# A change to a kernel

A Trainium2 kernel in raw Bass. Each change is traced through the code before it is run; then its result is given, and at the end why.

## The inputs

The reference program's inputs, by name, type and shape:

~~~text
x: float32 [3125, 128]
src: int32 [103125]
dst: int32 [103125]
edge_attr_16: float32 [103125, 16]
edge_weight: float32 [103125]
L0_gnn_W_enc: float32 [128, 128]
L0_gnn_b_enc: float32 [128]
L0_gnn_bn_gamma: float32 [128]
L0_gnn_bn_beta: float32 [128]
L0_gnn_bn_mean: float32 [128]
L0_gnn_bn_var: float32 [128]
L0_gnn_W1: float32 [128, 128]
L0_gnn_b1: float32 [128]
L0_gnn_W2: float32 [128, 128]
L0_gnn_b2: float32 [128]
L1_gnn_W_neigh: float32 [128, 128]
L1_gnn_W_self: float32 [128, 128]
L1_gnn_b_self: float32 [128]
L2_gnn_weights: float32 [5, 128, 128]
L2_gnn_biases: float32 [5, 128]
L2_gnn_edge_ws: float32 [5, 128, 16]
L2_gnn_edge_bs: float32 [5, 128]
L3_gnn_W: float32 [128, 128]
L3_gnn_edge_w: float32 [16, 128]
L3_gnn_b: float32 [128]
~~~

## The kernel

This version passes the check below. Parts that the changes do not touch are left out, as marked.

~~~python
from contextlib import ExitStack
import concourse.bass as bass
from concourse import mybir
import numpy as np
F32 = mybir.dt.float32
BF16 = mybir.dt.bfloat16
FP8 = mybir.dt.float8e4
I32 = mybir.dt.int32
ALU = mybir.AluOpType
ACT = mybir.ActivationFunctionType
AX = mybir.AxisListType
P = 128
N = 3125
NT = -(-N // P)
NP = NT * P
# ... lines 16 to 18 left out
ET = EC + 1
ELAST = E - P * EC
EK = 16
EPS = 1e-5
SLOTS = 64
ROWS = E // SLOTS + 2
# ... lines 25 to 31 stand in the diff
NGRP = ((PAIRS - 1) * P + CLAST) // CG
NBAT = NGRP * CG // CB
U = 8
NU = -(-ET // U)
# ... lines 36 to 45 left out
GT = 5
NG = NT // GT
DUMP = NP
# ... lines 49 to 60 stand in the diff
def dense_items():
    out = []
    for st, who in (("enc", "act"), ("gcn1", "act"), ("gcn2", "dve"), ("self", "dve")):
        out += [(st, c, w, who) for c, w in CHUNKS]
    out += [("neigh", 2 * q, min(2, NT - 2 * q), "dve") for q in range(PAIRS)]
    for l in range(5):
        out += [(f"edge{l}", c, w, "act" if l < 4 else "dve") for c, w in CHUNKS]
    out += [("last", c, w, "act") for c, w in CHUNKS]
    return out
def quick_program(nc, a, out, verdict, sems):
    with ExitStack() as ctx:
        def sb(name, shape, dt=F32):
# ... lines 73 to 80 stand in the diff
        T = sb("T", [P, NT, P])
        T3 = sb("T3", [P, NT, 3, P], BF16)
        PTc = sb("PTc", [P, 2, CH * P])
        W = sb("W", [P, 11, P])
        WEDGE = sb("WEDGE", [EK + 3, 5, P])
        big = sb("big", [P, 4 * NT * P])
        hot_low = sb("hot_low", [P, 2, CB * P], BF16)
        hot_high = sb("hot_high", [P, 2, 4, CB * NT], BF16)
        iota_b = sb("iota_b", [P, P], BF16)
# ... lines 90 to 93 left out
        deg = sb("deg", [P, 10, NT])
# ... lines 95 to 99 left out
        flags = sb("flags", [P, 9])
        idx = sb("idx", [P, 3, U], I32)
        deg_b = sb("deg_b", [P, NT], BF16)
        zero_b = sb("zero_b", [1, 512], BF16)
        ones_b = sb("ones_b", [P, 1], BF16)
        root = sb("root", [P, 2, NT])
        DEG_IN, DEG_OUT1, DIS, DIS2, INV, DISSQ, DIS2SQ, SQ, SQ2, IN1 = range(10)
# ... lines 107 to 112 left out
        WRAW = big[:, 3800:4056].rearrange("p (b f) -> p b f", b=2)
        EWR = big[:, 4056:4136].rearrange("p (l k) -> p l k", l=5)
        rows = big[:, 4500:4500 + 4 * P].rearrange("p (r f) -> p r f", r=4)
        dst_p = big[:, 5050:5050 + ET].bitcast(I32)
        dst_n = big[:, 5860:5860 + ET].bitcast(I32)
        not_less = big[:, 6670:6670 + ET]
        count_row = big[0:1, 7500:7500 + NP]
# ... lines 120 to 125 stand in the diff
        high_e = big[:, 3648:3648 + NU * U // 2].bitcast(BF16)
        picked = big[:, 4060:4060 + 2 * U * NT].rearrange("p (c j) -> p c j", j=NT)
        flat = T3[:, :, :, :].rearrange("p a b c -> p (a b c)")[:, 0:5 * 2 * PAIRS * SLOTS].rearrange(
            "p (k j s) -> p k j s", k=5, j=2 * PAIRS)
# ... lines 130 to 134 left out
        lists = big[:, 0:5 * COLS // 2].bitcast(BF16).rearrange("p (k m) -> p k m", k=5)
# ... lines 136 to 140 left out
        scratch = big[:, 7700:7700 + NP].bitcast(BF16).rearrange("p (b n) -> p b n", b=2)
        AW = big[:, :].rearrange("p (b j c) -> p b j c", b=4, j=NT)
        AUG = big[0:EK + 3, 0:NP]
# ... lines 144 to 151 left out
        ps = ctx.enter_context(nc.psum_tensor("quick_ps", [P, 8, 512], F32))
# ... lines 153 to 155 left out
        roots_d = nc.dram_tensor("quick_roots", [3, NP], F32).ap()
# ... lines 157 to 173 left out
        root_asked = sem("root_asked")
# ... lines 175 to 185 left out
        low_ready = sem("low_ready")
        high_ready = sem("high_ready")
        hot_ready = sem("hot_ready")
# ... lines 189 to 196 stand in the diff
        sq_in = sem("sq_in")
        dis_out = sem("dis_out")
        low_row_ready = sem("low_row_ready")
# ... lines 200 to 205 stand in the diff
        row_in = sem("row_in")
        p_ready = sem("p_ready")
        pt_ready = sem("pt_ready")
# ... lines 209 to 243 left out
        first_item, item_count, place = {}, {}, []
# ... lines 245 to 266 left out
        def _(sp):
# ... lines 268 to 304 left out
            for col, d in ((0, src_d), (2 * SLOTS, w_d)):
# ... lines 306 to 309 left out
                load(rows_d[n_full:n_full + 1, col:col + rest], tail, table_in)
                load(rows_d[n_full - 1:n_full, col + SLOTS:col + SLOTS + rest], tail, table_in)
            sp.wait_ge(sq_out, 1)
            sp.dma_start(roots_d[0:1, :].rearrange("o (j p) -> p (o j)", p=P), deg[:, SQ, :],
                         allow_slow_non_contiguous=True).then_inc(sq_in, 16)
            sp.wait_ge(sq_in, 16)
# ... lines 316 to 331 stand in the diff
                for r in range(4):
                    sp.wait_ge(low_made, i * 4 + (r + 1))
# ... lines 334 to 339 stand in the diff
            sp.wait_ge(row_in, 32)
            sp.dma_start(AUG[EK + 1:EK + 3, :], roots_d[1:3, :]).then_inc(aug_rows, 16)
            sp.dma_start(b3_row, a["L3_gnn_b"].rearrange("(o d) -> o d", o=1).broadcast_to([P, P])).then_inc(aug_rows, 16)
# ... lines 343 to 370 left out
            sp.dma_start(out[0:(NT - 1) * P, :].rearrange("(j p) f -> p j f", p=P),
                         X[:, 0:NT - 1, :]).then_inc(stored, 16)
            sp.dma_start(out[(NT - 1) * P:N, :], X[0:NLAST, NT - 1, :]).then_inc(stored, 16)
            sp.wait_ge(stored, 32)
        def wide(ap, n):
            return ap.unsqueeze(2).broadcast_to([ap.shape[0], ap.shape[1], n])
# ... lines 377 to 387 left out
        def _(pool):
# ... lines 389 to 400 left out
            pool.wait_ge(xw_out, 16 * item_count["last"])
# ... lines 402 to 411 left out
        def _(v):
            n = [0]
            def link(ins, wait=True):
                n[0] += 1
                ins.then_inc(dve_done, 1)
                if wait:
                    v.wait_ge(dve_done, n[0])
            tt, ts = v.tensor_tensor, v.tensor_scalar
# ... lines 420 to 486 left out
            v.sem_inc(root_asked, 1)
# ... lines 488 to 517 left out
            v.wait_ge(z_free_act, tiles_done_act("enc"))
# ... lines 519 to 522 left out
            spread = iota.unsqueeze(1).broadcast_to([P, NT, P])
# ... lines 524 to 528 left out
            one, two = M2[:, :, 0:SLOTS], M2[:, :, SLOTS:2 * SLOTS]
# ... lines 530 to 540 left out
            link(v.tensor_copy(flat[:, 2, 0:NT, :], one))
            link(tt(two, one, flat[:, 2, 0:NT, :], ALU.subtract))
            link(v.tensor_copy(flat[:, 3, 0:NT, :], two))
            link(tt(flat[:, 4, 0:NT, :], two, flat[:, 3, 0:NT, :], ALU.subtract))
            v.sem_inc(flat_ready, 1)
            def low_hot(b, m, lists, n_c):
# ... lines 547 to 576 stand in the diff
                base = SPLITS.index(st) * NSG
                def rest(g):
                    v.wait_ge(hi_ready, base + g + 1)
                    sl = GROUPS[g]
                    tt(T[:, sl, :], T[:, sl, :], T3[:, sl, 0, :], ALU.subtract).then_inc(r_ready, 1)
                def last(g):
                    v.wait_ge(mid_ready, base + g + 1)
                    sl = GROUPS[g]
                    tt(T3[:, sl, 2, :], T[:, sl, :], T3[:, sl, 1, :], ALU.subtract).then_inc(t3_ready, 1)
                for g in range(NSG):
                    rest(g)
                    if g:
                        last(g - 1)
                last(NSG - 1)
            def take(st, scale, tiles=None):
                for k in range(first_item[st], first_item[st] + item_count[st]):
                    if tiles is not None and k != tiles:
                        continue
                    c, w = items[k][1:3]
                    v.wait_ge(z_ready, k + 1)
                    for i in range(w):
                        ins = v.scalar_tensor_tensor(out=X[:, c + i, :], in0=z_bank(k)[:, i * P:(i + 1) * P],
                                                     scalar=deg[:, scale, c + i:c + i + 1], in1=X[:, c + i, :],
                                                     op0=ALU.mult, op1=ALU.add)
                    ins.then_inc(z_free_dve, 1)
                    v.wait_ge(*z_taken(k))
                    stats_of(c, w)
            def low_unit(u):
                v.wait_ge(low_got[u % 4], 16 * (u // 4 + 1))
                if u > 1:
                    v.wait_ge(looked, u - 1)
                ts(hot_low[:, u % 2, :], low_in[:, u % 4, :], own_row, None, ALU.is_equal).then_inc(low_made, 1)
            def high_pair(b):
                w = min(2 * U, NU * U - 2 * U * b)
                link(tt(hot_high[:, b % 2, 0:2, :].rearrange("p a (c j) -> p (a c) j", j=NT)[:, 0:w, :],
                        iota_b[:, 0:NT].unsqueeze(1).broadcast_to([P, w, NT]),
                        wide(high_e[:, 2 * U * b:2 * U * b + w], NT), ALU.is_equal), False)
                return n[0]
            made = [0]
            def look_pair(b):
                w = min(2 * U, NU * U - 2 * U * b)
                for u in range(2 * b + 2, min(2 * b + 4, NU)):
                    low_unit(u)
                v.wait_ge(looked, min(2 * b + 2, NU))
                v.wait_ge(dve_done, made[0])
                link(tt(picked[:, 0:w, :], ps[:, 4 + b % 4, 0:w * NT].rearrange("p (c j) -> p c j", j=NT),
                        hot_high[:, b % 2, 0:2, :].rearrange("p a (c j) -> p (a c) j", j=NT)[:, 0:w, :], ALU.mult), False)
                v.sem_inc(look_taken, 1)
                done = n[0]
                if 2 * b + 2 < NU:
                    made[0] = high_pair(b + 1)
                v.wait_ge(dve_done, done)
                link(v.tensor_reduce(dis_e[:, 2 * U * b:2 * U * b + w], picked[:, 0:w, :], AX.X, ALU.add))
# ... lines 630 to 637 left out
            def norm(out_t):
                v.wait_ge(dve_done, n[0])
                link(ts(root[:, 0, 0:NT], mv[:, :, 1], EPS, None, ALU.add))
                v.sem_inc(root_asked, 1)
                roots[0] += 1
                v.wait_ge(root_done, roots[0])
                link(v.reciprocal(sd[:, 0, :], root[:, 1, 0:NT]))
# ... lines 645 to 675 stand in the diff
            norm(T)
            v.sem_inc(x_ready, 1)
            for k in range(first_item["self"], first_item["self"] + item_count["self"]):
                c, w = items[k][1:3]
                v.wait_ge(z_ready, k + 1)
                tt(X[:, c:c + w, :], z_bank(k)[:, 0:w * P].rearrange("p (t f) -> p t f", t=w), T[:, c:c + w, :],
                   ALU.add).then_inc(z_free_dve, 1)
# ... lines 683 to 695 stand in the diff
                        tt(hot_high[:, b, 1:4, :].rearrange("p k (c j) -> p k c j", c=CB),
                           hot_high[:, b, 0:1, :].rearrange("p k (c j) -> p k c j", c=CB).broadcast_to([P, 3, CB, NT]),
                           wlists[:, 2:5, bass.ds(m, CB)].unsqueeze(3).broadcast_to([P, 3, CB, NT]),
                           ALU.mult).then_inc(hot_ready, 1)
                if q > 1:
                    take("neigh", INV, first_item["neigh"] + q - 2)
# ... lines 702 to 711 left out
            def attr_unit(u, r, k, got_n):
                v.wait_ge(ea_in[r], got_n)
                v.wait_ge(unit_used, k)
                tt(eas[:, r, :, 0:EK], ea_u[:, r, :, :], wide(dis_e[:, bass.ds(u * U, U)], EK), ALU.mult).then_inc(ea_taken, 1)
# ... lines 716 to 744 left out
            v.wait_ge(pt_ready, NI)
# ... lines 746 to 749 left out
            def product_unit(u, r, k, k2, got_n, more=True):
# ... lines 751 to 753 left out
                if more:
                    v.tensor_copy(idx[:, r, :], src_e[:, bass.ds((u + 3) * U, U)]).then_inc(idx_ready, 1)
                for h in range(2):
                    v.wait_ge(e_ready, k2 + h)
                    sl = G[:, r, 4 * h:4 * h + 4, :]
                    tt(sl, sl, ps[:, 7, :].rearrange("p (t f) -> p t f", t=4), ALU.mult).then_inc(msg_ready, 1)
# ... lines 760 to 781 left out
        def _(act):
            def root_of():
                roots[0] += 1
                act.wait_ge(root_asked, roots[0])
                if roots[0] == 1:
                    act.activation(root_bn[:, 1, :], root_bn[:, 0, :], ACT.Sqrt)
                act.activation(root[:, 1, :], root[:, 0, :], ACT.Sqrt).then_inc(root_done, 1)
            def move(k):
# ... lines 790 to 793 left out
                act.copy(PTc[:, place[k] % 2, 0:w], p_bank(k)[:, 0:w]).then_inc(pt_ready, 1)
            def take(k):
                st, c, w, _ = items[k]
                act.wait_ge(z_ready, k + 1)
                scale = {"gcn1": DISSQ}.get(st, DIS2SQ)
                if st in ("enc", "last"):
                    ins = act.activation(T[:, c:c + w, :].rearrange("p t f -> p (t f)"), z_bank(k)[:, 0:w * P],
                                         ACT.Relu if st == "enc" else ACT.Copy)
                    ins.then_inc(z_free_act, 1)
                else:
                    for i in range(w):
                        ins = act.activation(T[:, c + i, :], z_bank(k)[:, i * P:(i + 1) * P], ACT.Relu,
                                             scale=deg[:, scale, c + i:c + i + 1])
                    ins.then_inc(z_free_act, 1)
            def stage(st, extra=None):
                ks = range(first_item[st], first_item[st] + item_count[st])
                for k in ks:
                    move(k)
                    if items[k][3] == "act" and k > ks[0]:
                        take(k - 1)
                    if extra:
                        extra(k - ks[0])
                if items[ks[-1]][3] == "act":
                    take(ks[-1])
            def split(st):
                base = SPLITS.index(st) * NSG
                src_st = SOURCE[st]
                if src_st == "enc":
                    act.wait_ge(x_ready, 1)
                    act.wait_ge(turn_taken, 10)
                elif src_st == "neigh":
                    act.wait_ge(x_ready, 3)
                else:
                    act.wait_ge(*z_taken(first_item[src_st] + item_count[src_st] - 1))
                for g in range(NSG):
                    sl = GROUPS[g]
                    act.copy(T3[:, sl, 0, :], T[:, sl, :]).then_inc(hi_ready, 1)
                    if g:
                        mid(base, g - 1)
                mid(base, NSG - 1)
            def mid(base, g):
                sl = GROUPS[g]
                act.wait_ge(r_ready, base + g + 1)
                act.copy(T3[:, sl, 1, :], T[:, sl, :]).then_inc(mid_ready, 1)
            roots = [0]
            act.sem_inc(grp_free, 2)
            root_of()
            stage("enc")
            act.wait_ge(low_row_out, 16)
            for m in range(10):
                k, half = m // 2, m % 2
                w = (8 if half == 0 else PAIRS - 8) * P
# ... lines 846 to 856 stand in the diff
                lows[0] += 1
                act.activation(minus_low[:, 0:ca * COLS // CB].rearrange("p (m c) -> p m c", c=ca), theirs, ACT.Copy,
                               scale=-1.0).then_inc(lows_ready, 1)
                act.wait_ge(lows_ready, lows[0])
            def low_hots(k, b, m, ca):
                act.wait_ge(hot_used, k + 1)
                act.wait_ge(low_ready, k + 1)
                for c in range(ca):
                    ins = act.activation(squares[:, c * P:(c + 1) * P], iota_b[:, :], ACT.Square,
                                         bias=minus_low[:, bass.ds(m * ca + c, 1)])
                ins.then_inc(squared, 1)
                act.wait_ge(squared, k + 1)
                act.activation(hot_low[:, b, (CB - ca) * P:], squares[:, 0:ca * P], ACT.Relu, bias=ones[:, 0:1],
# ... lines 870 to 896 stand in the diff
            root_of()
            stage("self")
            act.wait_ge(wl_in, 16)
            k0 = first_item["neigh"]
            act.wait_ge(z_ready, k0)
            def sums_out(q, par, w):
                act.wait_ge(p_ready, q + (k0 + 1))
                act.wait_ge(z_ready, q + (k0 - 1))
                act.copy(PTc[:, par, 0:w * P], p_bank(k0 + par)[:, 0:w * P]).then_inc(pt_ready, 1)
            def pair_out(q, par, follow, last=False):
                n_g = CLAST // CG if last else P // CG
                for g in range(n_g):
                    if follow and g == n_g - 1:
                        sums_out(q - 1, 1 - par, 2)
# ... lines 911 to 922 stand in the diff
                pair_out(i * 2 + 2, 0, True)
            pair_out(PAIRS - 2, 1, True)
            pair_out(PAIRS - 1, 0, True, last=True)
            sums_out(PAIRS - 1, 0, NT - 2 * (PAIRS - 1))
            root_of()
# ... lines 928 to 932 left out
            def turn_unit(r, k):
                act.wait_ge(et_ready, k)
                act.copy(ea_t[:, r, :], ps[:, 7, 0:P]).then_inc(et_in, 1)
# ... lines 936 to 940 left out
            root_of()
        @block.tensor
        def _(pe):
# ... lines 944 to 949 stand in the diff
                return mm(ps[:, b, :], zero_b[0:1, 0:P], zero_b[0:1, :], start=True, stop=False, skip_group_check=True)
            def by_bank(unit):
                for b in range(-(-NU // UB)):
                    m = min(UB, NU - b * UB)
                    with pe.Fori(0, m // 3) as i:
# ... lines 955 to 987 left out
            mm(ps[:, 4, 64:64 + NT], ones, deg[:, DEG_IN, :], start=True, stop=True).then_inc(ptr_ready, 1)
            def product(k):
                st, c, w, _ = items[k]
                pe.wait_ge(pt_ready, k + 1)
# ... lines 992 to 995 left out
                for i in range(w):
                    to = z_bank(k)[:, i * P:(i + 1) * P]
# ... lines 998 to 1011 left out
            def buffers_free(k):
                if before(k) is not None:
                    pe.wait_ge(pt_ready, before(k) + 1)
            def turn(k, src):
                _, c, w, _ = items[k]
                buffers_free(k)
                for i in range(w):
# ... lines 1019 to 1024 stand in the diff
                    at = (u % 2 * U + t) * NT
                    ins = mm(ps[:, 4 + u // 2 % 4, at:at + NT], hot_low[:, u % 2, t * P:(t + 1) * P], deg_b[:, :],
                             start=True, stop=True)
                ins.then_inc(looked, 1)
            def spread(k, looks=None):
                st, c, w, _ = items[k]
                buffers_free(k)
                for j in range(NT):
                    if place[k] == 0:
                        for g, tiles in enumerate(GROUPS):
                            if tiles.start == j:
                                pe.wait_ge(t3_ready, SPLITS.index(st) * NSG + g + 1)
# ... lines 1037 to 1044 stand in the diff
                for k in ks:
                    fill(k)
                    if k > ks[0]:
                        product(k - 1)
                product(ks[-1])
            stage("enc", lambda k: turn(k, X))
# ... lines 1051 to 1061 left out
            def group(g, b0, first, parts):
                pe.wait_ge(grp_free, first)
                for b in range(2):
                    pe.wait_ge(hot_ready, b0 + b)
                    pe.wait_ge(low_ready, b0 + b + 1)
                    for c in range(CB):
                        at = (b * CB + c) * NT
                        for h in range(2):
                            sl = slice(h * SLOTS, (h + 1) * SLOTS)
                            for n_p, part in enumerate(parts):
# ... lines 1072 to 1098 stand in the diff
            def neigh(par, w, js):
                for j in js:
                    for i in range(w):
                        ins = mm(p_bank(k0 + par)[:, i * P:(i + 1) * P], T[:, j, :], AW[:, 2 * par + i, j, :],
# ... lines 1103 to 1109 stand in the diff
                pe.wait_ge(pt_ready, q + (k0 + 1))
                pe.wait_ge(z_free_dve, q + (z_taken(k0 - 1)[1] - 1))
                for i in range(w):
                    ins = mm(z_bank(k0 + par)[:, i * P:(i + 1) * P], PTc[:, par, i * P:(i + 1) * P], W[:, 3, :],
                             start=True, stop=True)
                ins.then_inc(z_ready, 1)
# ... lines 1116 to 1122 stand in the diff
                        upto = -(-NT * (g + 1) // (n_g - 1))
                        ins = neigh(1 - par, 2, range(done, upto))
                        done = upto
                        if upto == NT:
# ... lines 1127 to 1129 left out
            pe.wait_ge(pt_ready, k0)
# ... lines 1131 to 1135 left out
            pair_groups(PAIRS - 2, 1, True)
            pair_groups(PAIRS - 1, 0, True, CLAST // CG)
            w_last = NT - 2 * (PAIRS - 1)
            neigh_start(PAIRS - 1, 0, last=True)
# ... lines 1140 to 1146 stand in the diff
                pe.wait_ge(eas_ready, u + 1)
                for t in range(U):
                    ins = mm(ps[0:EK + 1, b, bass.ds(col, WIN)], eas[:, r, t, :], hot_d[:, r, t, :],
                             start=False, stop=False, skip_group_check=True)
# ... lines 1151 to 1158 left out
            mm(ps[0:1, 4, 0:1], sd[:, 1, 0:1], ones[:, 0:1], start=True, stop=True).then_inc(flag_mm, 1)
# ... lines 1160 to 1194 left out
    for st, kind, scale, loop in ((1, NONE, "dis", True), (2, NONE, "dis", True)):
# ... lines 1196 to 1198 left out
    for st in range(4, 9):
# ... lines 1200 to 1215 left out
def general_program(nc, a, out, verdict, sems):
    with ExitStack() as ctx:
        def sb(name, shape, dt=F32):
            return ctx.enter_context(nc.sbuf_tensor(name, shape, dt))
        def sem(name):
            return sems.enter_context(nc.semaphore(name))
        const = sb("const", [P, 4 * P + 1])
# ... lines 1223 to 1225 left out
        X = sb("X", [P, NT, P])
# ... lines 1227 to 1229 left out
        PT = sb("PT", [P, NP])
        XT = sb("XT", [P, NP])
        AUG = sb("AUG", [P, NP])
# ... lines 1233 to 1243 left out
        low = sb("low", [P, ET], BF16)
        high = sb("high", [P, ET], BF16)
        weight = sb("weight", [P, ET])
        attr = sb("attr", [P, ET, EK])
        deg = sb("deg", [P, 6, NT])
        hot_low = sb("hot_low", [P, 2, P], BF16)
        hot_high = sb("hot_high", [P, 2, 32], BF16)
        iota_b = sb("iota_b", [P, P], BF16)
# ... lines 1252 to 1254 left out
        same = sb("same", [P, P])
        before = sb("before", [P, P])
# ... lines 1257 to 1264 left out
        zeros = sb("zeros", [P, P])
# ... lines 1266 to 1283 left out
        hot_ready = sem("hot_ready")
        hot_used = sem("hot_used")
# ... lines 1286 to 1339 left out
        def _(sp):
            with sp.If(wanted(sp) == 1):
# ... lines 1342 to 1371 left out
                for s in order:
                    if s[0] == "sum":
# ... lines 1374 to 1377 left out
                        sp.dma_start(sums.rearrange("(j p) f -> p j f", p=P),
                                     zeros[:, :].unsqueeze(1).broadcast_to([P, NT + 1, P])).then_inc(zeroed, 16)
# ... lines 1380 to 1388 left out
                sp.dma_start(out[(NT - 1) * P:N, :], AG[0:NLAST, NT - 1, :]).then_inc(stored, 16)
# ... lines 1390 to 1392 left out
        def _(pool):
            with pool.If(wanted(pool) == 1):
                pool.sem_inc(tile_through, 1)
                k = 0
                for s in order:
                    if s[0] != "sum":
                        continue
                    with pool.Fori(0, ET) as t:
# ... lines 1401 to 1403 left out
                        pool.indirect_dma_start(
                            out=gathered[:, :], out_offset=None, in_=table[:, :],
                            in_offset=bass.IndirectOffsetOnAxis(ap=src_col[:, 0:1], axis=0)).then_inc(gather_done[k], 16)
# ... lines 1407 to 1409 left out
                        pool.indirect_dma_start(
                            out=sums[:, :], out_offset=bass.IndirectOffsetOnAxis(ap=row_col[:, 0:1], axis=0),
                            in_=joined[:, :], in_offset=None, compute_op=ALU.add).then_inc(scatter_done[k], 16)
# ... lines 1413 to 1418 left out
        def _(v):
            with v.If(wanted(v) == 1):
                n = [0]
                def link(ins, wait=True):
                    n[0] += 1
                    ins.then_inc(dve_done, 1)
                    if wait:
                        v.wait_ge(dve_done, n[0])
# ... lines 1427 to 1437 left out
                def histogram(which, slot, base):
# ... lines 1439 to 1442 left out
                    with v.Fori(0, ET // 2) as t2:
                        for b in range(2):
                            t = t2 * 2 + b
                            v.wait_ge(hot_used, t + (base + 1))
                            v.tensor_tensor(hot_low[:, b, :], iota_b[:, :],
                                            low[:, bass.ds(t, 1)].broadcast_to([P, P]), ALU.is_equal)
                            v.tensor_tensor(hot_high[:, b, 0:NT], iota_b[:, 0:NT],
                                            high[:, bass.ds(t, 1)].broadcast_to([P, NT]), ALU.is_equal).then_inc(hot_ready, 1)
                    v.wait_ge(hot_used, base + ET + 2)
# ... lines 1452 to 1508 left out
                for s in order:
# ... lines 1510 to 1530 left out
                    elif s[0] == "sum":
# ... lines 1532 to 1539 left out
                        with v.Fori(0, ET) as t:
# ... lines 1541 to 1543 left out
                            v.tensor_copy(src_col[:, :], src_i[:, bass.ds(t, 1)]).then_inc(dve_done, 1)
                            v.tensor_copy(row_f[:, :], dst_f[:, bass.ds(t, 1)]).then_inc(dve_done, 1)
                            v.tensor_copy(pay_col[:, 0:EK], attr[:, bass.ds(t, 1), :].rearrange("p o k -> p (o k)")).then_inc(dve_done, 1)
                            v.tensor_copy(pay_col[:, EK:EK + 1], weight[:, bass.ds(t, 1)]).then_inc(dve_done, 1)
# ... lines 1548 to 1552 left out
                            v.tensor_scalar(same[:, :], ps_row[:, 0:P], row_f[:, 0:1], None, ALU.is_equal).then_inc(dve_done, 1)
# ... lines 1554 to 1564 left out
                            v.tensor_tensor(row_col[:, :], to_dump[:, :], row_f[:, :], ALU.add).then_inc(dve_done, 1)
# ... lines 1566 to 1589 left out
        def _(act):
            with act.If(wanted(act) == 1):
                act.wait_ge(roots_asked, 1)
                act.activation(roots[:, 0:2 * NT], deg[:, 2:4, :].rearrange("p a b -> p (a b)"), ACT.Sqrt).then_inc(roots_done, 1)
                act.activation(roots[:, 64:64 + P], bn[:, 0, :], ACT.Sqrt).then_inc(roots_done, 1)
                z_k, k, norms = 2, 0, 0
                for s in order:
                    if s[0] == "turn":
                        to = {"PT": PT, "XT": XT, "AUG": AUG}[s[2]]
                        for g in range(NG):
                            act.wait_ge(z_ready, z_k + g + 1)
                            act.copy(to[:, g * GT * P:(g + 1) * GT * P], region(z_k + g)).then_inc(z_free_act, 1)
# ... lines 1602 to 1628 left out
        def _(pe):
            with pe.If(wanted(pe) == 1):
                pe.sem_inc(hot_used, 2)
                pe.wait_ge(loaded, 16 * len(N_LOADS))
                for h in range(2):
                    pe.matmul(ps_hist[:, 0:NT], zeros[:, :], zeros[:, 0:NT], start=True, stop=False, skip_group_check=True)
                    with pe.Fori(0, ET // 2) as t2:
                        for b in range(2):
                            t = t2 * 2 + b
                            pe.wait_ge(hot_ready, t + (h * ET + 1))
                            pe.matmul(ps_hist[:, 0:NT], hot_low[:, b, :], hot_high[:, b, 0:NT], start=False, stop=False,
                                      skip_group_check=True).then_inc(hot_used, 1)
# ... lines 1641 to 1650 left out
                for s in order:
# ... lines 1652 to 1665 left out
                    elif s[0] == "dense":
# ... lines 1667 to 1670 left out
                        for g in range(NG):
                            pe.wait_ge(z_free[fills[z_k + g - 2]], free_count(z_k + g - 2))
                            for i in range(GT):
                                c = slice((g * GT + i) * P, (g * GT + i + 1) * P)
                                to = tile(z_k + g, i)
# ... lines 1676 to 1684 left out
                    elif s[0] == "sum":
                        first = k * ET
                        with pe.Fori(0, ET) as t:
# ... lines 1688 to 1693 left out
                            pe.matmul(ps_sum[:, 0:P], same[:, :], msg[:, :], start=True, stop=True).then_inc(pe_sum, 1)
# ... lines 1695 to 1717 left out
~~~

## The check

Each version is built for the chip and then run in the instruction-level simulator with its race detector on. The run must end, and the outputs must be finite and agree with the reference within bounds. A version can fail by a data race, a semaphore race, a deadlock, NaN or inf, wrong values, a read of memory that it has not written, or a refusal by the build. The simulator fills memory that was never written with NaN and refuses most reads of bytes that still belong to an earlier tile.

## Change 1, to the kernel above

~~~diff
--- before.py
+++ after.py
@@ -25,7 +25,6 @@
 PAIRS = (NT + 1) // 2
 COLS = PAIRS * P
 CB = 8
-CA_COUNT = 1
 CA_WEIGHT = 2
 CG = 16
 CLAST = -(-NLAST // (2 * CG)) * 2 * CG
@@ -49,12 +48,15 @@
 LN_STAGES = (2, 3, 8)
 NONE, WEIGHT, ATTR, PROD = range(4)
 def quick_constants():
-    c = np.zeros((P, 4 * P + 1), np.float32)
+    c = np.zeros((P, 4 * P + 1 + 2 * NT), np.float32)
     c[:, 0:P] = np.eye(P)
     c[:, P:2 * P] = 1.0
     c[:, 2 * P:3 * P] = np.arange(P)[None, :]
     c[:, 3 * P:4 * P] = np.triu(np.ones((P, P)), 1)
     c[:, 4 * P] = np.arange(P)
+    c[:, 4 * P + 1:] = -5.0
+    c[0:SLOTS, 4 * P + 1:4 * P + 1 + NT] = np.arange(NT)
+    c[SLOTS:, 4 * P + 1 + NT:] = np.arange(NT)
     base = np.zeros((1, NU * U), np.float32)
     base[0] = np.repeat(USTEP * np.arange(NU) - WOFF, U)
     return {"c_quick": c, "c_base": base}
@@ -73,8 +75,9 @@
             return ctx.enter_context(nc.sbuf_tensor("quick_" + name, shape, dt))
         def sem(name):
             return sems.enter_context(nc.semaphore("quick_" + name))
-        const = sb("const", [P, 4 * P + 1])
+        const = sb("const", [P, 4 * P + 1 + 2 * NT])
         own_row = const[:, 4 * P:4 * P + 1]
+        iota_pair = const[:, 4 * P + 1:]
         ident, ones, iota, below = (const[:, i * P:(i + 1) * P] for i in range(4))
         A8 = sb("A8", [P, NT, NP], FP8)
         X = sb("X", [P, NT, P])
@@ -120,6 +123,8 @@
         pos_i = big[0:NU, 1000:1000 + 2 * U * P].bitcast(I32).rearrange("p (a c) -> p a c", a=2)
         pos_f = T[0:NU, 0:2 * U, :].rearrange("p (a g) c -> p a (g c)", a=2)
         base = dis_e
+        iota_low8 = big[:, 8000:8000 + CB * P // 2].bitcast(BF16).rearrange("p (l c) -> p l c", c=CB)
+        iota_pair8 = big[:, 8600:8600 + CB * NT].bitcast(BF16).rearrange("p (j c) -> p j c", c=CB)
         low_row = big[0:NU, 3100:3100 + U * P // 2].bitcast(BF16)
         low_in = big[:, 0:4 * U * P // 2].bitcast(BF16).rearrange("p (r c) -> p r c", r=4)
         most = big[:, 2048:2048 + NP // 2].bitcast(BF16)
@@ -189,8 +194,10 @@
         hot_used = sem("hot_used")
         grp_free = sem("grp_free")
         adj_ready = sem("adj_ready")
-        out_counted = sem("out_counted")
-        out_taken = sem("out_taken")
+        pair_hot = sem("pair_hot")
+        pair_used = sem("pair_used")
+        pair_free = sem("pair_free")
+        lists_done = sem("lists_done")
         sums_in = sem("sums_in")
         max_free = sem("max_free")
         sq_out = sem("sq_out")
@@ -200,6 +207,7 @@
         low_row_out = sem("low_row_out")
         low_made = sem("low_made")
         looked = sem("looked")
+        table_made = sem("table_made")
         look_taken = sem("look_taken")
         out_e_ready = sem("out_e_ready")
         out_e_rooted = sem("out_e_rooted")
@@ -316,16 +324,12 @@
             sp.wait_ge(turn_taken, 10)
             sp.dma_start(sq_row, roots_d[0:1, :]).then_inc(sq_in, 16)
             sp.dma_start(wlist_d[:, :, :], lists[:, :, :]).then_inc(wl_out, 16)
-            sp.wait_ge(dis_out, 1)
-            sp.dma_start(roots_d[1:2, :].rearrange("o (j p) -> p (o j)", p=P), deg[:, SQ2, :],
-                         allow_slow_non_contiguous=True).then_inc(row_in, 16)
-            sp.dma_start(roots_d[2:3, :].rearrange("o (j p) -> p (o j)", p=P), deg[:, DIS2, :],
-                         allow_slow_non_contiguous=True).then_inc(row_in, 16)
             def low_load(u, r):
                 sp.dma_start(low_in[:, r, :], low_d[0:1, bass.ds(u * (U * P), U * P)].broadcast_to([P, U * P])
                              ).then_inc(low_got[r], 16)
             sp.wait_ge(low_row_out, 16)
             sp.wait_ge(wl_out, 16)
+            sp.wait_ge(lists_done, 1)
             for r in range(4):
                 low_load(r, r)
             with sp.Fori(0, NU // 4 - 1) as i:
@@ -334,6 +338,11 @@
                     low_load(i * 4 + (r + 4), r)
             sp.wait_ge(low_made, NU - 4)
             low_load(NU - 1, 0)
+            sp.wait_ge(dis_out, 1)
+            sp.dma_start(roots_d[1:2, :].rearrange("o (j p) -> p (o j)", p=P), deg[:, SQ2, :],
+                         allow_slow_non_contiguous=True).then_inc(row_in, 16)
+            sp.dma_start(roots_d[2:3, :].rearrange("o (j p) -> p (o j)", p=P), deg[:, DIS2, :],
+                         allow_slow_non_contiguous=True).then_inc(row_in, 16)
             sp.wait_ge(p_ready, first_item["gcn2"] + item_count["gcn2"])
             sp.dma_start(wlists[:, :, :], wlist_d[:, :, :]).then_inc(wl_in, 16)
             sp.wait_ge(p_ready, first_item["neigh"] + item_count["neigh"])
@@ -547,30 +556,31 @@
                 return tt(hot_low[:, b, 0:n_c * P].rearrange("p (c l) -> p c l", c=n_c),
                           iota_b[:, :].unsqueeze(1).broadcast_to([P, n_c, P]),
                           wide(lists[:, 0, bass.ds(m, n_c)], P), ALU.is_equal)
-            def high_hot(b, m, lists=lists):
+            def high_hot(b, m, lists):
                 return tt(hot_high[:, b, 0, :].rearrange("p (c j) -> p c j", c=CB),
                           iota_b[:, 0:NT].unsqueeze(1).broadcast_to([P, CB, NT]),
                           wide(lists[:, 1, bass.ds(m, CB)], NT), ALU.is_equal)
             A8_words = A8[:, :, :].rearrange("p j n -> p (j n)").bitcast(I32).rearrange("p (j n) -> p j n", j=NT)
             link(v.memset(A8_words[:, :, ((NT - 1) * P + CLAST) // 4:], 0))
+            link(v.tensor_copy(iota_low8, wide(iota_b[:, :], CB)), False)
+            link(v.tensor_copy(iota_pair8, wide(iota_pair, CB)))
             v.wait_ge(turn_taken, 4)
+            def pair_hots(b, m):
+                def same(k, n):
+                    return lists[:, k, bass.ds(m, CB)].unsqueeze(1).broadcast_to([P, n, CB])
+                tt(hot_low[:, b, :].rearrange("p (l c) -> p l c", c=CB), iota_low8, same(0, P), ALU.is_equal)
+                return tt(hot_high[:, b, 0:2, :].rearrange("p a (j c) -> p (a j) c", c=CB), iota_pair8, same(1, 2 * NT),
+                          ALU.is_equal)
             with v.Fori(0, NBAT // 2) as i:
                 for b in range(2):
-                    v.wait_ge(hot_used, i * 2 + (b + 1))
-                    low_hot(b, (i * 2 + b) * CB, lists, CB - CA_COUNT)
-                    high_hot(b, (i * 2 + b) * CB).then_inc(hot_ready, 1)
-            v.wait_ge(out_counted, 1)
-            v.wait_ge(hot_used, NBAT + 2)
-            link(ts(deg[:, DEG_OUT1, :], ps[:, 0, 0:NT], 1.0, None, ALU.add))
-            v.sem_inc(out_taken, 1)
+                    v.wait_ge(pair_used, i * 2 + (b + 1))
+                    pair_hots(b, (i * 2 + b) * CB).then_inc(pair_hot, 1)
+            v.wait_ge(pair_used, NBAT + 2)
             v.wait_ge(wl_out, 16)
-            link(v.tensor_copy(deg_b[:, :], deg[:, DEG_OUT1, :]), False)
-            link(v.tensor_reduce(flags[:, 3:4], deg[:, DEG_OUT1, :], AX.X, ALU.max), False)
+            v.sem_inc(lists_done, 1)
             link(ts(dis_e[:, :].bitcast(I32), src_e[:, :], 7, None, ALU.arith_shift_right))
             link(v.tensor_copy(high_e, dis_e[:, :].bitcast(I32)))
-            link(v.tensor_copy(root[:, 0, 0:NT], deg[:, DEG_OUT1, :]))
-            v.sem_inc(root_asked, 1)
-            v.wait_ge(grp_free, NGRP + 2)
+            v.wait_ge(pair_free, NBAT + 4)
             for j in range(NT):
                 tt(A8[:, j, j * P:(j + 1) * P], A8[:, j, j * P:(j + 1) * P], ident_b[:, :], ALU.add, saturate=False).then_inc(adj_ready, 1)
             def split(st):
@@ -645,31 +655,35 @@
                 for j in range(NT):
                     ins = ts(out_t[:, j, :], X[:, j, :], mv[:, j, 0:1], sd[:, 0, j:j + 1], ALU.subtract, ALU.mult)
                 link(ins)
+            split("gcn1")
+            def row_max(j):
+                v.wait_ge(sums_in, j + 1)
+                if j:
+                    v.wait_ge(max_free, j)
+                one = scratch[:, 0, :] if j == 0 else most[:, :]
+                tt(most[:, :], one, scratch[:, j % 2, :], ALU.max).then_inc(max_free, 1)
+            for j in range(NT):
+                row_max(j)
+            v.wait_ge(max_free, NT)
+            link(v.tensor_copy(root[:, 0, 0:NT], deg[:, DEG_OUT1, :]))
+            v.sem_inc(root_asked, 1)
+            link(v.tensor_copy(deg_b[:, :], deg[:, DEG_OUT1, :]))
+            v.sem_inc(table_made, 1)
+            low_unit(0)
+            low_unit(1)
+            made[0] = high_pair(0)
+            split("gcn2")
+            link(v.tensor_reduce(flags[:, 8:9], most[:, :], AX.X, ALU.max), False)
+            link(v.tensor_reduce(flags[:, 3:4], deg[:, DEG_OUT1, :], AX.X, ALU.max), False)
             link(v.reciprocal(deg[:, DIS2SQ, :], deg[:, DEG_OUT1, :]), False)
             v.wait_ge(root_done, 2)
             link(v.tensor_copy(deg[:, SQ2, :], root[:, 1, 0:NT]), False)
             link(v.reciprocal(deg[:, DIS2, :], root[:, 1, 0:NT]))
             v.sem_inc(dis_out, 1)
-            split("gcn1")
-            def row_max(j):
-                v.wait_ge(sums_in, j + 1)
-                if j:
-                    v.wait_ge(max_free, j)
-                one = scratch[:, 0, 0:N + 1] if j == 0 else most[:, 0:N + 1]
-                tt(most[:, 0:N + 1], one, scratch[:, j % 2, 0:N + 1], ALU.max).then_inc(max_free, 1)
-            low_unit(0)
-            low_unit(1)
-            made[0] = high_pair(0)
-            for b in range(25):
+            for b in range(-(-NU // 2)):
                 look_pair(b)
-                row_max(b)
-            v.wait_ge(max_free, NT)
-            split("gcn2")
-            link(v.tensor_reduce(flags[:, 8:9], most[:, 0:N], AX.X, ALU.max), False)
-            for b in range(25, -(-NU // 2)):
-                look_pair(b)
-                if b in (34, 39, 44):
-                    take("gcn2", DIS, first_item["gcn2"] + (b - 34) // 5)
+                if b in (19, 29, 39):
+                    take("gcn2", DIS, first_item["gcn2"] + (b - 19) // 10)
             v.sem_inc(out_e_ready, 1)
             for k in range(first_item["gcn2"] + 3, first_item["gcn2"] + item_count["gcn2"]):
                 take("gcn2", DIS, k)
@@ -683,13 +697,12 @@
             v.wait_ge(out_e_rooted, 1)
             link(v.reciprocal(dis_e[:, :], dis_e[:, :]))
             v.wait_ge(wl_in, 16)
-            done0 = NBAT
             for q in range(PAIRS):
                 with v.Fori(0, (CLAST if q == PAIRS - 1 else P) // CB // 2) as i:
                     for b in range(2):
                         at = i * 2 + (b + q * (P // CB))
                         m = (i * 2 + b) * CB + q * P
-                        v.wait_ge(hot_used, i * 2 + (b + q * (P // CB) + done0 + 1))
+                        v.wait_ge(hot_used, i * 2 + (b + q * (P // CB) + 1))
                         high_hot(b, m, wlists).then_inc(high_ready, 1)
                         low_hot(b, m, wlists, CB - CA_WEIGHT)
                         v.wait_ge(high_ready, i * 2 + (b + q * (P // CB) + 1))
@@ -846,11 +859,9 @@
                 act.wait_ge(turn_ready, m + 1)
                 to = lists[:, k, half * 8 * P:half * 8 * P + w]
                 act.copy(to, psb[:, 4 + m % 4, 0:w]).then_inc(turn_taken, 1)
-            def from_group(g, out_a, out_b, **narrow):
+            def from_group(g, out_a, out_b):
                 for h, to in enumerate((out_a, out_b)):
-                    if to is not None:
-                        ins = act.activation(to, ps[:, 4 + 2 * g + h, 0:CG * NT].rearrange("p (c j) -> p j c", c=CG),
-                                             ACT.Copy, **narrow)
+                    ins = act.copy(to, ps[:, 4 + 2 * g + h, 0:CG * NT].rearrange("p (c j) -> p j c", c=CG))
                 ins.then_inc(grp_free, 1)
             def minus_lows(lists, ca):
                 theirs = lists[:, 0, :].rearrange("p (m c) -> p m c", c=CB)[:, :, CB - ca:CB]
@@ -870,27 +881,25 @@
                                scale=-1.0).then_inc(low_ready, 1)
             lows = [0]
             act.sem_inc(low_ready, 1)
-            minus_lows(lists, CA_COUNT)
-            low_hots(0, 0, 0, CA_COUNT)
-            low_hots(1, 1, 1, CA_COUNT)
-            for m in range(NGRP):
-                q, g = m // (P // CG), m % 2
-                col = q * 2 * P + m % (P // CG) * CG
-                second = None if q == PAIRS - 1 else A8[:, :, col + P:col + P + CG]
-                for b in range(2 if m + 1 < NGRP else 0):
-                    low_hots(2 * m + 2 + b, b, 2 * m + 2 + b, CA_COUNT)
-                act.wait_ge(hot_used, 2 * m + 2 + 2)
-                from_group(g, A8[:, :, col:col + CG], second, saturate=False)
-            root_of()
+            act.sem_inc(pair_free, 4)
+            for m in range(NBAT):
+                q, c = m // (P // CB), m % (P // CB) * CB
+                n_h = 1 if q == PAIRS - 1 else 2
+                act.wait_ge(pair_used, m + 1 + 2)
+                act.activation(A8[:, :, 2 * q * P:(2 * q + n_h) * P].rearrange("p j (h c) -> p h j c", h=n_h)[:, :, :, c:c + CB],
+                               ps[:, 4 + m % 4, 0:CB * 2 * NT].rearrange("p (c h j) -> p h j c", c=CB, h=2)[:, 0:n_h, :, :],
+                               ACT.Copy, saturate=False).then_inc(pair_free, 1)
             split("gcn1")
             def row_copies(i):
                 for j in range(5 * i, min(5 * i + 5, NT)):
                     act.wait_ge(adj_ready, NT)
                     if j >= 2:
                         act.wait_ge(max_free, j - 1)
-                    act.copy(scratch[:, j % 2, 0:N + 1], A8[:, j, 0:N + 1]).then_inc(sums_in, 1)
+                    act.activation(scratch[:, j % 2, :], A8[:, j, :], ACT.Copy,
+                                   accum_out=deg[:, DEG_OUT1, j:j + 1]).then_inc(sums_in, 1)
             stage("gcn1", row_copies)
             split("gcn2")
+            root_of()
             stage("gcn2")
             act.wait_ge(out_e_ready, 1)
             act.activation(dis_e[:, :], dis_e[:, :], ACT.Sqrt).then_inc(out_e_rooted, 1)
@@ -911,12 +920,12 @@
                     if not (last and g == n_g - 1):
                         for b in range(2):
                             m = q * (P // CB) + (2 * g + 2 + b)
-                            low_hots(m + NBAT, b, m, CA_WEIGHT)
-                    act.wait_ge(hot_used, q * (P // CB) + (2 * g + 2 + 2 + NBAT))
+                            low_hots(m, b, m, CA_WEIGHT)
+                    act.wait_ge(hot_used, q * (P // CB) + (2 * g + 2 + 2))
                     from_group(g % 2, AW[:, 2 * par, :, g * CG:(g + 1) * CG], AW[:, 2 * par + 1, :, g * CG:(g + 1) * CG])
             minus_lows(wlists, CA_WEIGHT)
-            low_hots(NBAT, 0, 0, CA_WEIGHT)
-            low_hots(NBAT + 1, 1, 1, CA_WEIGHT)
+            low_hots(0, 0, 0, CA_WEIGHT)
+            low_hots(1, 1, 1, CA_WEIGHT)
             pair_out(0, 0, False)
             with act.Fori(0, (PAIRS - 1) // 2 - 1) as i:
                 pair_out(i * 2 + 1, 1, True)
@@ -944,6 +953,7 @@
             mm = pe.matmul
             pe.sem_inc(hist_used, 3)
             pe.sem_inc(hot_used, 2)
+            pe.sem_inc(pair_used, 2)
             pe.sem_inc(unit_used, 3)
             pe.sem_inc(gathered_used, 3)
             def zero_bank(b):
@@ -1019,6 +1029,8 @@
                     ins = pe.transpose(p_bank(k)[:, i * P:(i + 1) * P], src[:, c + i, :], ident)
                 ins.then_inc(p_ready, 1)
             def look_up(u):
+                if u == 0:
+                    pe.wait_ge(table_made, 1)
                 pe.wait_ge(low_made, u + 1)
                 pe.wait_ge(look_taken, u // 2 + 1)
                 for t in range(U):
@@ -1037,8 +1049,8 @@
                     for part in range(3):
                         ins = mm(p_bank(k)[:, 0:w * P], T3[:, j, part, :], A8[:, j, c * P:(c + w) * P],
                                  start=(j == 0 and part == 0), stop=(j == NT - 1 and part == 2))
-                    if looks and j % 2 and j // 2 < len(looks):
-                        look_up(looks[j // 2])
+                    if looks and j >= 2 and j - 2 < len(looks):
+                        look_up(looks[j - 2])
                 ins.then_inc(p_ready, 1)
             def stage(st, fill):
                 ks = range(first_item[st], first_item[st] + item_count[st])
@@ -1072,27 +1084,26 @@
                                 ins = mm(ps[:, 4 + 2 * g + h, at:at + NT], hot_low[sl, b, c * P:(c + 1) * P],
                                          hot_high[sl, b, part, c * NT:(c + 1) * NT],
                                          start=(n_p == 0), stop=(n_p == len(parts) - 1))
-                        if parts == (0,):
-                            ins = mm(ps[:, 0, 0:NT], hot_low[:, b, c * P:(c + 1) * P],
-                                     hot_high[:, b, 0, c * NT:(c + 1) * NT], start=False, stop=False,
-                                     skip_group_check=True)
                     ins.then_inc(hot_used, 1)
-            pe.wait_ge(pt_ready, first_item["enc"] + item_count["enc"])
-            zero_bank(0)
-            with pe.Fori(0, NGRP // 2) as i:
-                for g in range(2):
-                    group(g, i * 4 + (2 * g + 1), i * 2 + (g + 1), (0,))
-            pe.sem_inc(out_counted, 1)
+            def pair_batch(r, k):
+                pe.wait_ge(pair_free, k)
+                pe.wait_ge(pair_hot, k)
+                low = hot_low[:, r % 2, :].rearrange("p (l c) -> p c l", c=CB)
+                high = hot_high[:, r % 2, 0:2, :].rearrange("p a (j c) -> p c (a j)", c=CB)
+                for c in range(CB):
+                    ins = mm(ps[:, 4 + r, c * 2 * NT:(c + 1) * 2 * NT], low[:, c, :], high[:, c, :], start=True, stop=True)
+                ins.then_inc(pair_used, 1)
+            with pe.Fori(0, NBAT // 4) as i:
+                for r in range(4):
+                    pair_batch(r, i * 4 + (r + 1))
             pe.wait_ge(adj_ready, NT)
-            pe.wait_ge(out_taken, 1)
             pe.wait_ge(sq_in, 32)
             pe.sem_inc(look_taken, 4)
-            for st, u0 in (("gcn1", 0), ("gcn2", 50)):
-                def spread_and_look(k):
-                    c = place[k] - 1
-                    upto = NU if u0 and c == 4 else u0 + 10 * c + 10
-                    spread(k, range(u0 + 10 * c, upto) if 0 <= c < 5 else None)
-                stage(st, spread_and_look)
+            def spread_and_look(k):
+                c = place[k] - 1
+                spread(k, range(20 * c, NU if c == 4 else 20 * c + 20) if 0 <= c < 5 else None)
+            stage("gcn1", spread)
+            stage("gcn2", spread_and_look)
             pe.wait_ge(x_ready, 2)
             stage("self", lambda k: turn(k, T))
             k0 = first_item["neigh"]
@@ -1103,7 +1114,7 @@
                                  start=False, stop=False, skip_group_check=True)
                 return ins
             def neigh_start(q, par, last=False):
-                pe.wait_ge(grp_free, 2 * NGRP + 2 if last else q * (P // CG) + (NGRP + P // CG + 2))
+                pe.wait_ge(grp_free, NGRP + 2 if last else q * (P // CG) + (P // CG + 2))
                 pe.wait_ge(pt_ready, q + (k0 - 1))
                 zero_bank(par)
             def neigh_product(q, par, w):
@@ -1116,7 +1127,7 @@
             def pair_groups(q, par, follow, n_g=P // CG):
                 done = 0
                 for g in range(n_g):
-                    group(g % 2, q * (P // CB) + (2 * g + 1 + NBAT), q * (P // CG) + (g + 1 + NGRP), (1, 2, 3))
+                    group(g % 2, q * (P // CB) + (2 * g + 1), q * (P // CG) + (g + 1), (1, 2, 3))
                     if follow and g < n_g - 1:
                         if g == 0:
                             neigh_start(q - 1, 1 - par)
@@ -1140,7 +1151,7 @@
             neigh(0, w_last, range(NT)).then_inc(p_ready, 1)
             neigh_product(PAIRS - 1, 0, w_last)
             pe.wait_ge(x_ready, 3)
-            pe.wait_ge(grp_free, 2 * NGRP + 2)
+            pe.wait_ge(grp_free, NGRP + 2)
             for b in range(7):
                 zero_bank(b)
             def attr_unit(b, col, r, u, _):
~~~

### Trace

1. The hunks in order.
   - Constants: `CA_COUNT` goes; `c_quick` grows by 2·NT = 50 columns; `const` grows by 200 bytes, with the view `iota_pair`.
   - Views `iota_low8` (big words 8000–8511) and `iota_pair8` (8600–8799).
   - Semaphores `pair_hot`, `pair_used`, `pair_free`, `lists_done`, `table_made` arrive; `out_counted`, `out_taken` go.
   - SP: `low_load` now waits `lists_done`; the `dis_out` DMAs move behind the low loads.
   - VectorE: `pair_hots` builds the one-hots; the out-degree histogram goes; `row_max`, the look-ups and the takes are reordered; NBAT offsets go.
   - ScalarE: one activation per batch moves banks 4–7 into A8; `accum_out` fills `DEG_OUT1`; `root_of` moves.
   - TensorE: `pair_batch` replaces `group` in counting; the look-ups all move to gcn2; offsets shrink.

2. Sizes. NT = 25, NP = 3200, PAIRS = 13. With NLAST = 53, CLAST = 64, so NGRP = 1600/16 = 100 and NBAT = 200. `Fori(0, NBAT // 4)` gives 50 trips of 4, and the VectorE loop gives 100 trips of 2: both 200. The SP loads 0–3, the loop to 4·(NU//4) − 1, then NU − 1 imply NU = 101.

3. Operands. `iota_low8` is 512 words = 1024 bf16 = 128 × 8. `iota_pair8` is 200 words = 400 bf16 = 50 × 8. In `high`, a has step 200 and j has step 8 with count 25, so `(a j)` merges to step 8, count 50. A batch fills 8·50 = 400 fp32 of one bank, under 512. All use `start=True` on disjoint columns with no accumulation, so clearing the bank's bits harms nothing. The ScalarE patterns are [P, 2, 25, 8]. Legal.

4. Is all of A8 written, now that `row_copies` reads all 3200 columns? Batches 192–199 have q = 12, n_h = 1 and c = 0…56, covering 3072–3135. The memset starts at word 3136/4 = 784 and covers 3136–3199. Earlier pairs cover both halves. Closed.

5. Does `accum_out` give the old degree? The old value was the count plus 1.0. The rows are read after `act.wait_ge(adj_ready, NT)`, so the identity supplies the 1. VectorE reads `DEG_OUT1` after `sums_in` 25. The value matches, subject to the padding values, whose lines are left out.

6. Memory reuse. `low_in` (0–2047) lies over `lists` (0–4159). `lists_done` follows `pair_used` 202 and `wl_out` 16, so both VectorE and the list store are finished. `high_e` (3648–4051) is written after `wl_out`. `most` ends at 3648, exactly where `high_e` begins. `scratch` (7700–10899) lies over both new iota views, but ScalarE writes it after `adj_ready` 25, after every `pair_hots`. Closed on the printed lines.

7. Counting handshakes. `pair_used` starts at 2: batch 0 needs 1, batch 2 needs 3, batch 199 needs 200. ScalarE waits m + 3, so batch m is done. `pair_free` starts at 4: batch 4 needs 5, which is the activation of m = 0. The diagonal add waits 204. The reuse inside the loop is ordered.

8. What frees banks 4–7 for the first four batches? The list turns use them: `act.copy(to, psb[:, 4 + m % 4, 0:w]).then_inc(turn_taken, 1)`, so m = 8 reads bank 4, m = 9 bank 5, m = 6 bank 6 and m = 7 bank 7. Previously the first group waited `low_ready` 2. That came from `low_hots(0, …)`, behind `minus_lows` with its `act.wait_ge(lows_ready, lows[0])`, on a ScalarE op queued after every turn copy in a strict FIFO. This chain is removed.

9. The new waits of batch 0 are `pair_free` 1 and `pair_hot` 1. The first is met by `act.sem_inc(pair_free, 4)`, a standalone increment with no wait between it and the last copies. By the Trainium skill's PSUM page, an increment carried by a sequencer instruction waits only for dispatch of earlier instructions and is not a completion signal. ScalarE has passed `act.wait_ge(turn_ready, 10)`, which shows the transposes are written, but copies 8 and 9 may still be queued or running.

10. Does `pair_hot` close it? VectorE begins after `v.wait_ge(turn_taken, 4)` and `pair_used` 1. Batches 0 and 1 can be built while turns 4–9 go on. It orders nothing after turn 3.

11. Does TensorE's own order close it? Its transpose for turn 9 reuses bank 5 and needs turn 5 taken, so `turn_taken` 6. The turn loop itself is left out; the printed lines show no TensorE wait for `turn_taken` 10. The waits at 10 that are printed are on SP and in ScalarE's later `split`.

12. A concrete schedule. Copy 8 moves 1024 columns of bank 4 and copy 9 moves 640. Turn 9's five transposes finish while copy 8 runs; ScalarE queues copy 9 and increments `pair_free`. TensorE sees 4 and `pair_hot` ≥ 1 and writes bank 4 while ScalarE reads it. That is an unordered overlap and a bank collision on the same quadrants.

13. Is a bare increment elsewhere evidence of completion? `look_pair` issues `link(..., False)` then `v.sem_inc(look_taken, 1)`. Reuse of bank 4 by u = 8 also needs `low_made` 9, which comes from `look_pair(3)`, after `v.wait_ge(dve_done, done)` in pair 0. That place is ordered independently, so it proves nothing for step 9.

14. Remaining places. The gcn2 looks number 20, 20, 20, 20 and 21, within NT − 2 = 23 positions. `take` item 0 at b = 19 needs only looks 0–19, and items 1 and 2 follow likewise; no cycle. `root_of` 2 comes after ScalarE's gcn2 split, and VectorE waits `root_done` after its own split; no cycle. In neigh, `hot_used`, `low_ready` and `grp_free` drop matching offsets: pair q needs 8q + 10, the last 102. Consistent.

15. Weighing. Values, coverage, counts and waits close on the printed lines. The fault found is the hand-over of PSUM banks 4 and 5 from the turn copies to `pair_batch`, guarded only by an increment that does not follow completion. A wait in the left-out turn lines could close it. The forecast is a data race there.

Verdict before the run: it fails with a data race (chance of passing: 42 in 100).

### Result

The version passed the check. It also gave the right result on a Trainium2 chip.

## Why change 1 passed

A near version deadlocked:

~~~text
DeadlockException: Deadlock detected!
simulate(): machine quiescent with 63 timeline(s) still parked — deadlock:
  core 0 I-103: parked on SemWait { wait: SyncWait { sync_type: semaphore, id: 141, ant_name: Some("quick_dis_out"), wait_mode: sem_ge_imm, wait_value: Some(1), wait_reg: None }, receive_overhead_ns: 0 }
  core 0 I-368: parked on SemWait { wait: SyncWait { sync_type: semaphore, id: 168, ant_name: Some("quick_xw_out"), wait_mode: sem_ge_imm, wait_value: Some(112), wait_reg: None }, receive_overhead_ns: 8 }
[cut]
~~~

From that version to this one:

~~~diff
--- before.py
+++ after.py
@@ -325,9 +325,4 @@
             sp.dma_start(sq_row, roots_d[0:1, :]).then_inc(sq_in, 16)
             sp.dma_start(wlist_d[:, :, :], lists[:, :, :]).then_inc(wl_out, 16)
-            sp.wait_ge(dis_out, 1)
-            sp.dma_start(roots_d[1:2, :].rearrange("o (j p) -> p (o j)", p=P), deg[:, SQ2, :],
-                         allow_slow_non_contiguous=True).then_inc(row_in, 16)
-            sp.dma_start(roots_d[2:3, :].rearrange("o (j p) -> p (o j)", p=P), deg[:, DIS2, :],
-                         allow_slow_non_contiguous=True).then_inc(row_in, 16)
             def low_load(u, r):
                 sp.dma_start(low_in[:, r, :], low_d[0:1, bass.ds(u * (U * P), U * P)].broadcast_to([P, U * P])
@@ -344,4 +339,9 @@
             sp.wait_ge(low_made, NU - 4)
             low_load(NU - 1, 0)
+            sp.wait_ge(dis_out, 1)
+            sp.dma_start(roots_d[1:2, :].rearrange("o (j p) -> p (o j)", p=P), deg[:, SQ2, :],
+                         allow_slow_non_contiguous=True).then_inc(row_in, 16)
+            sp.dma_start(roots_d[2:3, :].rearrange("o (j p) -> p (o j)", p=P), deg[:, DIS2, :],
+                         allow_slow_non_contiguous=True).then_inc(row_in, 16)
             sp.wait_ge(p_ready, first_item["gcn2"] + item_count["gcn2"])
             sp.dma_start(wlists[:, :, :], wlist_d[:, :, :]).then_inc(wl_in, 16)
~~~

The easiest break is the order of SP against VectorE. VectorE now runs `low_unit(0)`, `low_unit(1)` and `split("gcn2")` before `v.sem_inc(dis_out, 1)`. `low_unit` starts with `v.wait_ge(low_got[u % 4], 16 * (u // 4 + 1))`, which only SP's `low_load` raises.

In the near version `sp.wait_ge(dis_out, 1)` stood ahead of `low_load`. SP waited for VectorE, and VectorE waited for SP's first load. The message shows the `quick_dis_out` wait for 1 parked. The `quick_xw_out` wait for 112 is likely the Pool queue's wait, starved downstream.

This version puts the `dis_out` wait after `low_load(NU - 1, 0)`. Loads 0 to 3 then need only `low_row_out`, `wl_out` and `lists_done`, all given earlier. Later loads need `low_made`, which VectorE raises without waiting for anything behind SP's `dis_out` wait: `root_done` 2 comes from ScalarE after its gcn2 split. The first printed wait for `row_in` is SP's own, before the load into `AUG`, so the two root stores may come late.

In the kernel before the change, `dis_out` was incremented before `low_unit(0)`, so the early wait was harmless. The rule comes from the code: each queue runs its waits in program order.

The trace in hindsight. No step traced SP's moved `dis_out` wait. Step 1 lists the move, and step 14 says "no cycle" after checking only the takes and `root_of`. Following `sp.wait_ge(dis_out, 1)` to its increment behind `low_unit(0)`, then to `low_got`, would have shown the risk and the line that closes it.

Steps 9 to 12 and 15 went wrong as a forecast. The concern about the bare `act.sem_inc(pair_free, 4)` agrees with the Trainium skill's PSUM page, but step 12 called the overlap unordered after step 11 had noted that TensorE's turn loop is not printed. The run reported no race on banks 4 and 5; what orders them is not visible, likely an unprinted TensorE wait or the simulator's treatment of that increment. The simulator pass does not settle that hand-over on the chip, where one right result is reported.

The recounted sizes, semaphore values and look-up counts in steps 2 to 7 and 14 hold, given NU = 101. Step 2 says that the SP loads imply this value, but the loads fix only that NU leaves remainder 1 when divided by 4; the lines that set NU are not all printed.

To carry over. When an increment is moved later on one engine's queue, follow every wait for it on the other queues and check that nothing behind that wait is needed before the increment.
